# A change to a kernel

A Trainium2 kernel in raw Bass. Each change is traced through the code before it is run; then its result is given, and at the end why.

## The inputs

From the reference program:

~~~python
kernel_name = 'mk_lm_tower_d1_tok_ids512_r4_9efc51'
~~~

The reference program's inputs, by name, type and shape:

~~~text
x: int32 [32, 128]
itok_BS_0_21: int32 [32, 128]
L0_tok_W_embed: float32 [22, 128]
L0_tok_W_proj: float32 [128, 128]
L0_tok_b_proj: float32 [128]
L0_tok_W_gap: float32 [256]
L0_tok_b_gap: float32 [1]
L0_attn_Wq: float32 [8, 16]
L0_attn_Wk: float32 [8, 16]
L0_attn_Wv: float32 [8, 16, 16]
L0_attn_Wm: float32 [128, 128]
L0_ffn_Wg: float32 [128, 8]
L0_ffn_W: float32 [8, 128, 512]
L0_ffn_V: float32 [8, 128, 512]
L0_ffn_W2: float32 [8, 512, 128]
~~~

## The kernel

This version passes the check below. Parts that the changes do not touch are left out, as marked.

~~~python
import concourse.bass as bass
from concourse import mybir
from contextlib import ExitStack
def tower(nc, tok_x, tok_y, we_t, w_proj, b_proj, w_gap, b_gap, iota66, wqk_pl, wv_bd, w_m, w_g, w_up, v_up, w_down,
          eye, below, head_mask, row_consts, rank8, region0, out):
    f32 = mybir.dt.float32
    i32 = mybir.dt.int32
    ALU = mybir.AluOpType
    ACT = mybir.ActivationFunctionType
    AX = mybir.AxisListType
    NB, T, E = 32, 128, 128
    NV = we_t.shape[1]
# ... lines 13 to 29 left out
    with ctx:
        def sb(name, shape, dt=f32):
            return ctx.enter_context(nc.sbuf_tensor(name, shape, dt))
        def pb(name, shape, dt=f32):
            return ctx.enter_context(nc.psum_tensor(name, shape, dt))
        def sem(name):
            return ctx.enter_context(nc.semaphore(name))
# ... lines 37 to 68 left out
        h1 = thf
# ... lines 70 to 95 left out
            at += size
            parts.append(part.rearrange("p (a b c) -> p a b c", b=shape[1], c=shape[2]) if len(shape) == 3
                         else part.rearrange("p (a c) -> p a c", c=shape[1]))
        U, V, M, X, TH, N, C3 = parts
        free = D[:, at - (RING + 3 * ROWS) * H:at]
        tokx = TH[0:V3, SKEW:SKEW + NB * T // H, :].rearrange("p a c -> p (a c)").bitcast(i32)
        toky = free[0:NV, 0:NB * T].bitcast(i32)
        gy = free[0:V3, 0:NB * T // 2].bitcast(bf16)
        ohx, ohy = (free[0:n, NB * T * k // 2:NB * T * (k + 1) // 2].bitcast(bf16) for k, n in ((2, V3), (3, NV)))
        ye = al("ye", [128, H + 2], i32)
        te = al("te", [128, H + 2])
        yz = al("yz", [128, 1], i32)
        tz = al("tz", [128, 1])
        xz = al("xz", [128, 1])
        lz = al("lz", [128, 1])
        mz = al("mz", [128, 1])
        raw_v = al("raw_v", [E, E])
        raw_m = al("raw_m", [E, E])
        raw_below = al("raw_below", [128, 128])
        tokid = al("tokid", [128, NB, 2], i32)
        bgap2 = al("bgap2", [128, 1])
        zt = al("zt", [E, NV])
        gm = al("gm", [NV, NV])
        gpart = al("gpart", [NV, 3, NV], bf16)
        gleft = al("gleft", [NV, 2, NV])
        uv = al("uv", [NV, 2])
        cnt = al("cnt", [NV, 2, 4, NB])
        thr = al("thr", [T, NB, T])
        align.close()
        wup_hi, wup_lo, vup_hi, vup_lo = (
            sb(n, [128, NX, F], fr) for n in ("wup_hi", "wup_lo", "vup_hi", "vup_lo"))
        wdn = sb("wdn", [128, NX, FC, E])
        def parts_of(c):
            kind, e = c // NX, c % NX
            staged = stage[c % 2][:]
            hi, lo = ((wup_hi, wup_lo), (vup_hi, vup_lo))[kind]
            return hi[:, e, :], lo[:, e, :], staged
        h0q = [sb(f"h0q{k}", [T, 4, T]) for k in range(2)]
        gb = sb("gb", [T, 4, T])
        xf = sb("xf", [T, 4, T])
        xb = sb("xb", [T, 4, T])
        stage = [sb(f"stage{k}", [128, F]) for k in range(2)]
        x1 = [sb(f"x1{k}", [T, 4, T]) for k in range(2)]
        xn = [sb(f"xn{k}", [T, 4, T]) for k in range(2)]
        xnt = [sb(f"xnt{k}", [128, 512]) for k in range(2)]
        rden = sb("rden", [128, T])
        heads_sb = sb("heads_sb", [128, 4, T])
        ybuf = sb("ybuf", [T, 4, T])
        ont = [sb(f"ont{k}", [128, 5 * T]) for k in range(2)]
        x3t = sb("x3t", [128, 512])
        sq = [sb(f"sq{k}", [128, 1024]) for k in range(3)]
        pt = [sb(f"pt{k}", [128, 1024]) for k in range(2)]
        qk_hi = sb("qk_hi", [128, 128], fr)
        qk_x = sb("qk_x", [128, 128])
        qk_k = sb("qk_k", [128, 128])
        qs = [sb(f"qs{k}", [128, 128], fr) for k in range(2)]
        kx = [sb(f"kx{k}", [128, 1024], fr) for k in range(2)]
        va = [sb(f"va{k}", [128, 4, NH, 2 * HD]) for k in range(2)]
        pay = [sb(f"pay{k}", [128, 4, 2, ROW]) for k in range(3)]
        st6 = sb("st6", [128, 4, 6])
        mv = sb("mv", [128, 2, 4, 2])
        r1 = sb("r1", [128, 2, 2, 4])
# ... lines 158 to 164 stand in the diff
        ohk = sb("ohk", [128, 2, 4, NX])
        msk = sb("msk", [128, 5, NX], bf16)
        top = sb("top", [128, 2, 4])
        first = sb("first", [128, 4])
        gate = sb("gate", [128, 2, 4])
        rank = sb("rank", [128, 4, NX])
        slotf = sb("slotf", [128, 2, 4])
        slot = sb("slot", [128, NQ, 2, 4], i32)
        tilesf = sb("tilesf", [128, TILES])
        tilf = sb("tilf", [128, 2, TILES])
        past = sb("past", [128, TILES, NX])
        ones8 = sb("ones8", [128, NX])
        xrow = [stage[k // 2][:, ROW * (k % 2):ROW * (k % 2) + ROW] for k in range(4)]
        yrow = [ybuf[:, k, :] for k in range(4)]
        xcol_hi = [sb(f"xcol_hi{k}", [128, T], fr)[:, :] for k in range(2)]
        xcol_lo = [sb(f"xcol_lo{k}", [128, T], fr)[:, :] for k in range(2)]
        act_up = [sq[0][:, F * k:F * k + F] for k in range(2)]
        hid = [sq[1][:, F * k:F * k + F] for k in range(2)]
        hidt = xnt
        dest = sb("dest", [128, 4], i32)
        rowgate = sb("rowgate", [128, 4])
        ya = [sq[q // 2][:, 512 * (q % 2):512 * (q % 2) + 512].rearrange("p (b j) -> p b j", j=T)
              for q in range(NQ - 2)] + [t[:, :, :] for t in x1]
        yb = [t.rearrange("p (b j) -> p b j", j=T) if len(t.shape) == 2 else t for t in
              [pt[0][:, 0:512], pt[0][:, 512:1024], pt[1][:, 0:512], pt[1][:, 512:1024],
               h0q[0][:, :, :], h0q[1][:, :, :], gb[:, :, :], xf[:, :, :]]]
        s_in = sem("s_in")
        s_tok = sem("s_tok")
        s_oh = sem("s_oh")
        s_cnt = sem("s_cnt")
        s_small = sem("s_small")
        s_smallv = sem("s_smallv")
        s_gyp = sem("s_gyp")
        s_gy = sem("s_gy")
        s_thp = sem("s_thp")
        s_thf = sem("s_thf")
        s_thr = sem("s_thr")
        s_th = [sem(f"s_th{c}") for c in range(BLKS)]
        s_gap = sem("s_gap")
        s_edge = sem("s_edge")
        s_init = sem("s_init")
        s_above = sem("s_above")
        s_row = sem("s_row")
        s_weigh = sem("s_weigh")
        s_add = sem("s_add")
        s_lin = sem("s_lin")
        s_diff = sem("s_diff")
        s_coef = sem("s_coef")
        s_ren = sem("s_ren")
        s_lst = [sem(f"s_lst{c}") for c in range(BLKS)]
        s_zm = sem("s_zm")
        s_zl = sem("s_zl")
        s_zd = sem("s_zd")
        s_zp = sem("s_zp")
        s_e2 = sem("s_e2")
        s_out = sem("s_out")
        s_ohy = sem("s_ohy")
        s_tokx = sem("s_tokx")
        s_thw = [sem(f"s_thw{c}") for c in range(BLKS)]
        s_qkh = sem("s_qkh")
        s_stage = [sem(f"s_stage{k}") for k in range(2)]
        s_whi = sem("s_whi")
        s_wlo = sem("s_wlo")
        s_wd = sem("s_wd")
        s_wraw = sem("s_wraw")
        s_sent = sem("s_sent")
        s_rkc = sem("s_rkc")
        s_xcl = sem("s_xcl")
        s_const = sem("s_const")
        s_consts = sem("s_consts")
        s_ldq = [sem(f"s_ldq{q}") for q in range(NQ)]
        s_half = sem("s_half")
        s_h0 = sem("s_h0")
        s_ldx = [sem(f"s_ldx{q}") for q in range(NQ)]
        s_dv = sem("s_dv")
        s_xn = sem("s_xn")
# ... lines 241 to 246 stand in the diff
        s_va = sem("s_va")
        s_qkp = sem("s_qkp")
        s_qk = sem("s_qk")
        s_d = sem("s_d")
        s_sq = sem("s_sq")
        s_mn = sem("s_mn")
        s_p = sem("s_p")
        s_ptp = sem("s_ptp")
        s_pta = sem("s_pta")
        s_ptd = sem("s_ptd")
        s_o = sem("s_o")
        s_num = sem("s_num")
        s_rden = sem("s_rden")
        s_bc = sem("s_bc")
        s_on = sem("s_on")
        s_rp = sem("s_rp")
        s_h1 = sem("s_h1")
        s_x3 = sem("s_x3")
        s_x3c = sem("s_x3c")
        s_x3tp = sem("s_x3tp")
        s_x3t = sem("s_x3t")
        s_lgp = sem("s_lgp")
        s_df = sem("s_df")
        s_ex = sem("s_ex")
        s_msk = sem("s_msk")
        s_rkp = sem("s_rkp")
        s_slot = sem("s_slot")
        s_pay = sem("s_pay")
        s_pad0 = sem("s_pad0")
        s_table = sem("s_table")
        s_counts = sem("s_counts")
        s_padw = sem("s_padw")
        s_xr = [sem(f"s_xr{k}") for k in range(4)]
        s_xc = sem("s_xc")
        s_xcp = sem("s_xcp")
        s_up = sem("s_up")
        s_silu = sem("s_silu")
        s_hid = sem("s_hid")
        s_htp = sem("s_htp")
        s_ht = sem("s_ht")
        s_dn = sem("s_dn")
        s_y = sem("s_y")
        s_dest = sem("s_dest")
        s_ys = [sem(f"s_ys{k}") for k in range(4)]
        s_yl = [sem(f"s_yl{q}") for q in range(NQ)]
        s_fin = sem("s_fin")
        s_sc = [sem(f"s_sc{k}") for k in range(8)]
        block = ctx.enter_context(nc.Block())
        def need(eng, s, n):
            if n > 0:
                eng.wait_ge(s, n)
        def shifted(t, row, rows, second):
            a = t[:, row:row + rows, 0:H]
            return bass.AP(tensor=a.tensor, offset=a.offset, ap=[a.ap[0], [H + 1, rows], [1, second], [1, H]])
        def cells(t, s, lo, hi):
            return t[:, s, lo:hi]
        def span(c, h):
            lo, hi = max(c * ROWS, SKEW * h), min((c + 1) * ROWS, T + SKEW * h)
            return lo, hi
        def lane_rows(t, d, h, lo, hi):
            lo, hi = lo - SKEW * h, hi - SKEW * h
# ... lines 308 to 336 left out
        def pair(piece, n, ahead):
            if 0 <= n + ahead < NB:
                piece(n + ahead)
        def quad(piece, n, ahead):
            if (n + ahead) % 4 == 0 and 0 <= n + ahead < NB:
                piece((n + ahead) // 4)
        def late(piece, n, ahead, by):
            q = (n + ahead) // 4
            if (n + ahead) % 4 == 0 and 0 <= q < NQ - 3:
                piece(q)
            q = (n + ahead + by) // 4
            if (n + ahead + by) % 4 == 0 and NQ - 3 <= q < NQ:
                piece(q)
        def pta(n):
            return n + (n + 1) // 2
        def ptd(n):
            return n // 2
        def at_tile(k):
            return slice(k, k + 1) if isinstance(k, int) else bass.ds(k, 1)
        def round_of(k, c):
            return 16 * (k // 4 + 1) if isinstance(k, int) else (k - c) * 4 + 16
        CHUNKS = 2 * NX
        stored = [128] * (BLKS - 1) + [192]
        @block.sync
        def _(sp):
            sp.dma_start(toky[:], tok_y.partition_broadcast(NV)).then_inc(s_tok, 16)
            sp.dma_start(tokx[:], tok_x.partition_broadcast(V3)).then_inc(s_tokx, 16)
            sp.wait_ge(s_thf, NQ)
            sp.wait_ge(s_thr, NQ)
            for c in range(BLKS):
                lo, hi = c * ROWS, min((c + 1) * ROWS, T)
                sp.dma_start(th_dram[0][:, lo:hi, :].rearrange("b i j -> i b j"), thf[lo:hi, :, :]).then_inc(s_thw[c], 16)
                sp.dma_start(th_dram[1][:, T - hi:T - lo, :].rearrange("b i j -> i b j"),
                             thr[T - hi:T - lo, :, :]).then_inc(s_thw[c], 16)
                sp.wait_ge(s_thw[c], 32)
                sp.wait_ge(s_cnt, 2)
                for h in range(2):
                    lo, hi = span(c, h)
                    for d in range(2):
                        lane = 64 * h + 32 * d
                        sp.dma_start(TH[lane:lane + 32, lo:hi, :],
                                     lane_rows(th_dram, d, h, lo, hi)).then_inc(s_th[c], 16)
            def store_rows(c, first, end):
                for h in range(2):
                    lo, hi = span(c, h)
                    lo, hi = max(lo, c * ROWS + first), min(hi, c * ROWS + end)
                    if lo >= hi:
                        continue
                    at = slot_of(c, lo - c * ROWS + 1)
                    for d in range(2):
                        lanes = slice(64 * h + 32 * d, 64 * h + 32 * d + 32)
                        gauge = M[lanes, at:at + hi - lo, 1:H + 1] if d else N[lanes, lo % RING:lo % RING + hi - lo, :]
                        sp.dma_start(lane_rows(g_dram, d, h, lo, hi), gauge).then_inc(s_lst[c], 16)
                        sp.dma_start(lane_rows(x_dram, d, h, lo, hi),
                                     X[lanes, at:at + hi - lo, 1:H + 1]).then_inc(s_lst[c], 16)
            for c in range(BLKS - 1):
                sp.wait_ge(s_lin, ROWS * (c + 1))
                store_rows(c, 0, ROWS)
            sp.wait_ge(s_lin, STEPS - SKEW)
            store_rows(BLKS - 1, 0, ROWS - SKEW)
            sp.wait_ge(s_lin, STEPS)
            store_rows(BLKS - 1, ROWS - SKEW, ROWS)
            for c in range(BLKS):
                sp.wait_ge(s_lst[c], stored[c])
            def load_gauge(q):
                need(sp, s_hx, q - 1)
                need(sp, s_e2, q)
                b = slice(4 * q, 4 * q + 4)
                sp.dma_start(h0q[q % 2][:], g_dram[0, b].rearrange("b i j -> i b j")).then_inc(s_ldq[q], 16)
                sp.dma_start(gb[:], g_dram[1, b].rearrange("b i j -> i b j")).then_inc(s_ldq[q], 16)
            def load_linear(q):
                need(sp, s_h0, q)
                b = slice(4 * q, 4 * q + 4)
                sp.dma_start(xf[:], x_dram[0, b].rearrange("b i j -> i b j")).then_inc(s_ldx[q], 16)
                sp.dma_start(xb[:], x_dram[1, b].rearrange("b i j -> i b j")).then_inc(s_ldx[q], 16)
            def load_weights(c):
                kind, e = c // NX, c % NX
                need(sp, s_whi, c - 1)
                need(sp, s_wlo, c - 1)
                sp.dma_start(stage[c % 2][:], (w_up, v_up)[kind][e]).then_inc(s_stage[c % 2], 16)
            def load_down(e):
                sp.dma_start(wdn[:, e, :, :], w_down[e].rearrange("(c p) n -> p c n", p=128)).then_inc(s_wd, 16)
            for n in STEPS_OF_ATTENTION:
                quad(load_linear, n, 14)
                quad(load_gauge, n, 17)
                if 0 <= n + 3 < CHUNKS:
                    load_weights(n + 3)
                if CHUNKS <= n < CHUNKS + NX:
                    load_down(n - CHUNKS)
            sp.wait_ge(s_pad0, 2)
            sp.dma_start(xd_dram[NX * REG:NX * REG + 128, :], padt[:]).then_inc(s_padw, 16)
            sp.wait_ge(s_whi, CHUNKS)
            sp.wait_ge(s_wlo, CHUNKS)
            def pad(e):
                sp.wait_ge(s_counts, 1)
                row = sp.value_load(tili[0:1, 2, e:e + 1], min_val=0, max_val=NX * REG)
                sp.dma_start(xd_dram[bass.ds(row, 128), :], padt[:]).then_inc(s_padw, 16)
            def rows_sent(quads, tables):
                for k in range(8):
                    sp.wait_ge(s_sc[k], 16 * quads)
                sp.wait_ge(s_table, tables)
            def load(k, c):
                row = sp.value_load(tili[0:1, 0, bass.ds(k, 1)] if not isinstance(k, int) else tili[0:1, 0, k:k + 1],
                                    min_val=0, max_val=NX * REG)
                if not (isinstance(k, int) and k < 4):
                    sp.wait_ge(s_xcp, k - 3)
                    sp.wait_ge(s_dest, k - 3)
                sp.dma_start(xrow[c], xd_dram[bass.ds(row, 128), :]).then_inc(s_xr[c], 16)
            rows_sent(HALF // 4, 1)
            for k in range(UNROLLED):
                if k == EARLY:
                    rows_sent(NQ, 2)
                    sp.wait_ge(s_padw, 16 * (NX + 1))
                load(k, k % 4)
                if 0 <= k - PADS_AT < NX:
                    pad(k - PADS_AT)
            with sp.Fori(UNROLLED, ROUNDS_END, 4) as t:
                for c in range(4):
                    load(t + c, c)
            for k in range(ROUNDS_END, TILES):
                load(k, k % 4)
            for c in range(4):
                sp.wait_ge(s_ys[c], 16 * len(range(c, TILES, 4)))
            for q in range(NQ):
                b = slice(4 * q, 4 * q + 4)
                y = y_dram.rearrange("(k b t) e -> k t b e", k=2, t=T)
                sp.dma_start(ya[q], y[0][:, b, :]).then_inc(s_yl[q], 16)
                sp.dma_start(yb[q], y[1][:, b, :]).then_inc(s_yl[q], 16)
            for q in range(NQ):
                b = slice(4 * q, 4 * q + 4)
                sp.wait_ge(s_fin, 2 * q + 2)
                sp.dma_start(out[b].rearrange("b i j -> i b j"), h1[:, b, :]).then_inc(s_out, 16)
            sp.wait_ge(s_out, 16 * NQ)
        @block.tensor
        def _(pe):
# ... lines 472 to 506 left out
            def turn_tokens(q):
                pe.wait_ge(s_xn, q + 1)
                need(pe, s_x3t, q - 4)
# ... lines 510 to 512 left out
            def project(q):
                r = q % 2
                pe.wait_ge(s_xnt, q + 1)
                need(pe, s_msk, q - 4)
# ... lines 517 to 520 left out
            def distances(n):
# ... lines 522 to 524 left out
                need(pe, s_sq, n)
# ... lines 526 to 529 left out
            def turn_and_attend(n):
                turned = n - 1
                q, k = turned // 4, turned % 4
                if n < NB:
                    pe.wait_ge(s_p, n + 1)
                    need(pe, s_pta, pta(n))
                    need(pe, s_ptd, ptd(n))
                if n > 0:
                    need(pe, s_pta, pta(n))
                    need(pe, s_ptd, ptd(n))
                    pe.wait_ge(s_va, q + 1)
                    if k == 0:
                        need(pe, s_num, 2 * q)
                    if k == 3:
                        need(pe, s_h1, q)
# ... lines 545 to 572 left out
            def turn_inputs(q):
                pe.wait_ge(s_x3, q + 1)
                pe.wait_ge(s_xnt, min(q + 5, NQ))
                need(pe, s_x3t, q)
# ... lines 577 to 579 left out
            def gate_logits(q):
                pe.wait_ge(s_x3t, q + 1)
                pe.wait_ge(s_qk, min(q + 5, NQ))
                need(pe, s_msk, q)
                need(pe, s_rkc, q)
# ... lines 585 to 660 left out
            for n in STEPS_OF_ATTENTION:
# ... lines 662 to 669 left out
                quad(turn_tokens, n, 8)
                quad(spread, n, -5)
                late(gate_logits, n, -13, 1)
                quad(merge, n, -6)
                quad(turn_inputs, n, -10)
                late(ranks, n, -15, 1)
                quad(project, n, 5)
# ... lines 677 to 688 left out
        def _(act):
# ... lines 690 to 744 left out
            def root(k, c, n):
# ... lines 746 to 748 left out
                nc.scalar.activation(r1[:, c, 0:n, :], lnv[:, c, 0:n, :], ACT.Exp, scale=-0.5).then_inc(s_root, 1)
            rounds = [0]
            def posterior(q):
                act.wait_ge(s_e2, q + 1)
                nc.scalar.activation(h0q[q % 2][:], h0q[q % 2][:], ACT.Exp).then_inc(s_half, 1)
# ... lines 754 to 761 left out
            def tokens_high(q):
                act.wait_ge(s_xntp, q + 1)
                need(act, s_qkp, q - 1)
                nc.scalar.activation(xnt[q % 2][:], ps[:, 0, :], ACT.Copy).then_inc(s_xnt, 1)
            def values(q):
                need(act, s_o, 4 * q - 4)
                act.wait_ge(s_xn, q + 1)
# ... lines 769 to 774 left out
            def qk_high(q):
                act.wait_ge(s_qkp, q + 1)
                need(act, s_qk, q)
                nc.scalar.activation(qk_hi[:], ps[:, 2, 0:T], ACT.Copy).then_inc(s_qkh, 1)
            def square(n):
                act.wait_ge(s_d, n + 1)
                need(act, s_ptp, n - 2)
# ... lines 782 to 789 left out
            def turned(n):
                act.wait_ge(s_ptp, n + 1)
                need(act, s_o, n - 1)
# ... lines 793 to 795 left out
            def numerators(q):
                act.wait_ge(s_o, 4 * q + 4)
                need(act, s_rp, q - 1)
                nc.scalar.activation(ont[q % 2][:, 0:4 * T], ps[:, 7, :], ACT.Copy).then_inc(s_num, 1)
                nc.scalar.activation(ont[q % 2][:, 4 * T:5 * T], ps[:, 1, 0:T], ACT.Copy).then_inc(s_num, 1)
            def copy_inputs(q):
                act.wait_ge(s_x3, q + 1)
                need(act, s_sent, q - 2)
                nc.scalar.activation(pay[q % 3][:, :, 1, 0:E], pay[q % 3][:, :, 0, 0:E], ACT.Copy).then_inc(s_x3c, 1)
            def inputs(q):
                act.wait_ge(s_x3tp, q + 1)
                need(act, s_lgp, q)
# ... lines 808 to 840 left out
            for n in STEPS_OF_ATTENTION:
                pair(square, n, 2)
                quad(qk_high, n, 4)
                pair(exponentials, n, 1)
                pair(turned, n, 0)
                quad(numerators, n, -4)
                quad(root_second, n, -8)
                quad(tokens_high, n, 7)
                quad(copy_inputs, n, -10)
                quad(inputs, n, -11)
                quad(root_first, n, 10)
                quad(posterior, n, 13)
                quad(values, n, 2)
                quad(gates, n, -15)
# ... lines 855 to 857 left out
                    columns(0, 0)
                k = n - START
                if 0 <= k < UNROLLED:
                    act_tile(k, k % 4, head=True)
            with act.Fori(UNROLLED, ROUNDS_END, 4) as t:
                for c in range(4):
                    act_tile(t + c, c)
            for k in range(ROUNDS_END, TILES + 1):
                act_tile(k, k % 4, tail=max(0, k - TILES + 2))
        @block.gpsimd
        def _(pool):
            pool.memset(padt[:], 0.0).then_inc(s_pad0, 1)
            pool.wait_ge(s_pad0, 1)
            pool.memset(padt[:, E:E + 1], float(2 * NB * T)).then_inc(s_pad0, 1)
            pool.iota(tili[:, 3, 0:TILES], [[1, TILES]], base=0, channel_multiplier=0)
            pool.memset(ones_sb[:], 1.0).then_inc(s_consts, 1)
            pool.iota(tokid[:], [[T, NB], [NB * T, 2]], base=0, channel_multiplier=1).then_inc(s_consts, 1)
            pool.memset(M[:, :, 0:1], NEG)
            pool.memset(X[:, :, 0:1], X0)
            pool.memset(X[:, 0, 1:H + 1], X0)
            pool.memset(spread_sb[:], 0.0)
            pool.memset(ones_f[:], 1.0).then_inc(s_init, 1)
            pool.wait_ge(s_init, 1)
            for j in range(8):
                pool.memset(spread_sb[:, j, j::8], 1.0)
            pool.memset(M[0:64, 0, 1:H + 1], NEG)
            pool.memset(M[0:64, 0, 0:1], 0.0)
            pool.memset(TH[0:64, T:STEPS, :], 0.0).then_inc(s_init, 1)
            pool.wait_ge(s_init, 2)
            pool.memset(M[64:128, 0, 1:H + 1], 0.0)
            pool.memset(TH[64:128, 0, :], 0.0)
            pool.memset(TH[64:128, 1, :], -NEG).then_inc(s_init, 1)
            for i in range(BLKS):
                for k in range(ROWS):
                    s, at = i * ROWS + k, slot_of(i, k)
                    n = N[:, s % RING, :]
                    pool.wait_ge(s_add, i * ADDS + k + 1)
                    pool.tensor_tensor(C3[:, k, 0:2, :], shifted(M, at, 1, 2),
                                       bass.AP(tensor=n.tensor, offset=n.offset,
                                               ap=[n.ap[0], [H, 1], [0, 2], [1, H]]),
                                       ALU.subtract).then_inc(s_diff, 1)
                    pool.tensor_tensor(C3[:, k, 2, :], M[:, at + 1, 0:H], n, ALU.subtract).then_inc(s_diff, 1)
            for c in range(BLKS):
                pool.wait_ge(s_lst[c], stored[c])
            pool.memset(msk[:, 4, :], 0.0)
            for r in range(2):
                pool.memset(va[r][:], 0.0).then_inc(s_consts, 1)
            pool.wait_ge(s_const, 16 * 10)
            for k in range(4):
                eye = eye_sb[:, 2 * k:2 * k + 1]
                of_heads = bass.AP(tensor=eye.tensor, offset=eye.offset, ap=[eye.ap[0], [32, 4], [1, 2], [0, HD]])
                m = pool.tensor_copy(heads_sb[:, k, :].rearrange("p (c j d) -> p c j d", j=2, d=HD), of_heads)
            m.then_inc(s_consts, 1)
            def send(q, pairs):
                pool.wait_ge(s_slot, q + 1)
                pool.wait_ge(s_x3c, q + 1)
                pool.wait_ge(s_pay, q + 1)
                for k in pairs:
                    for j in range(2):
                        pool.indirect_dma_start(xd_dram, bass.IndirectOffsetOnAxis(slot[:, q, j, k:k + 1], 0),
                                                pay[q % 3][:, k, j, :], None).then_inc(s_sc[2 * k + j], 16)
            def send_two(q):
# ... lines 920 to 925 stand in the diff
                for k in range(8):
                    pool.wait_ge(s_sc[k], 16 * q + 16)
                pool.engine_nop().then_inc(s_sent, 1)
            def scatter(k, c):
                pool.wait_ge(s_dest, k + 1)
                pool.wait_ge(s_y, k + 1)
                pool.nop(nofuse=True)
# ... lines 933 to 938 stand in the diff
                k = n - START - 3
                if k >= 0:
                    scatter(k, k % 4)
            for k in range(UNROLLED - 3, UNROLLED):
                scatter(k, k % 4)
            with pool.Fori(UNROLLED, ROUNDS_END, 4) as t:
                for c in range(4):
                    scatter(t + c, c)
            for k in range(ROUNDS_END, TILES):
                scatter(k, k % 4)
        @block.vector
        def _(dve):
            chain = [0]
            def link(ins):
                chain[0] += 1
                ins.then_inc(s_dv, 1)
                dve.wait_ge(s_dv, chain[0])
            V_ = nc.vector
            dve.wait_ge(s_small, 1)
            V_.tensor_scalar(zt[:], ps[:, 0, 0:NV], bproj_sb[:, 0:1], None, ALU.add).then_inc(s_smallv, 1)
            dve.wait_ge(s_in, 16 * 6)
            dve.wait_ge(s_tok, 16)
            V_.tensor_scalar(ohy[:], toky[:], iota_sb[0:NV, 0:1], None, ALU.is_equal).then_inc(s_ohy, 1)
            dve.wait_ge(s_small, 2)
            V_.tensor_copy(uv[:], ps[0:NV, 2, 0:2])
            link(V_.tensor_copy(gm[:], ps[0:NV, 1, 0:NV]))
            link(V_.tensor_copy(gpart[:, 0, :], gm[:]))
            link(V_.tensor_tensor(gleft[:, 0, :], gm[:], gpart[:, 0, :], ALU.subtract))
            link(V_.tensor_copy(gpart[:, 1, :], gleft[:, 0, :]))
            link(V_.tensor_tensor(gleft[:, 1, :], gleft[:, 0, :], gpart[:, 1, :], ALU.subtract))
            V_.tensor_copy(gpart[:, 2, :], gleft[:, 1, :]).then_inc(s_smallv, 1)
            dve.wait_ge(s_tokx, 16)
            V_.tensor_scalar(ohx[:], tokx[:], iota_sb[:, 0:1], None, ALU.is_equal).then_inc(s_oh, 1)
            dve.wait_ge(s_ohy, 1)
            V_.reduce_sum(cnt[:, 1, 0, :], ohy[:, :].rearrange("p (b i) -> p b i", i=T), AX.X).then_inc(s_cnt, 1)
            for q in range(8):
                dve.wait_ge(s_thf, q + 1)
                V_.tensor_copy(thr[:, 4 * q:4 * q + 4, :],
                               ps[:, q, :].rearrange("p (b j) -> p b j", j=T)[:, :, ::-1]).then_inc(s_thr, 1)
            dve.wait_ge(s_oh, 1)
            V_.reduce_sum(cnt[:, 0, 0, :], ohx[0:NV, :].rearrange("p (b i) -> p b i", i=T), AX.X).then_inc(s_cnt, 1)
            dve.wait_ge(s_cnt, 2)
            for k in range(1, 4):
                m = V_.tensor_copy(cnt[:, :, k, :], cnt[:, :, 0, :])
            m.then_inc(s_cnt, 1)
            link(V_.tensor_scalar(bgap2[:], bgap_sb[:], -2.0, None, ALU.mult))
            dve.wait_ge(s_small, 3)
            V_.tensor_scalar(n2a[:], ps[:, 0, 0:1], -2.0 / T, bgap2[:, 0:1], ALU.mult, ALU.add).then_inc(s_gap, 1)
            dve.wait_ge(s_consts, 2)
            V_.tensor_copy(tokf[:], tokid[:])
            V_.tensor_copy(run[:, 0, :], region_sb[:]).then_inc(s_consts, 1)
            dve.wait_ge(s_gap, 1)
            dve.wait_ge(s_init, 3)
            dve.wait_ge(s_consts, 3)
            def row(t, s):
                return cells(t, s, 1, H + 1)
            for i in range(BLKS):
                def best_from_above(k):
                    at = slot_of(i, k)
                    need(dve, s_row, i * ROWS + k)
                    if k == 0:
                        need(dve, s_ren, 4 * i)
                    nc.vector.scalar_tensor_tensor(above(k), cells(M, at, 0, H), n2a[:, 0:1], row(M, at),
                                                   ALU.add, ALU.max).then_inc(s_above, 1)
                def weigh(k):
                    at = slot_of(i, k)
                    need(dve, s_lin, i * ROWS + k)
                    dve.wait_ge(s_coef, 2 * (i * ROWS + k + 1))
                    if k == 0:
                        need(dve, s_ren, 4 * i)
                    x = shifted(X, at, 1, 2)
                    x = bass.AP(tensor=x.tensor, offset=x.offset, ap=[x.ap[0], x.ap[2], x.ap[3]])
                    nc.vector.tensor_tensor(U[:, k % 2], x, weights_of(i * ROWS + k)[:, 0:2, :], ALU.mult).then_inc(s_weigh, 1)
# ... lines 1012 to 1036 left out
                def sum_of_row(k):
# ... lines 1038 to 1041 left out
                    nc.vector.tensor_tensor_scan(row(X, at), weights_of(i * ROWS + k)[:, 2, :], V[:, k % 2, :], cells(X, at, 0, 1),
                                                 ALU.mult, ALU.add).then_inc(s_lin, 1)
# ... lines 1044 to 1054 left out
                if i < BLKS - 1:
# ... lines 1056 to 1063 left out
                    nc.vector.tensor_scalar(te[:], ye[:], -float(X0_BITS), LN2 / ONE, ALU.add, ALU.mult).then_inc(s_ren, 1)
                    nc.vector.tensor_scalar(from_row(X, 2).bitcast(i32), from_row(X, 0).bitcast(i32), MANTISSA, X0_BITS,
                                            ALU.bitwise_and, ALU.bitwise_or).then_inc(s_ren, 1)
                    dve.wait_ge(s_ren, 4 * i + 2)
                    nc.vector.tensor_tensor(from_row(M, 2), from_row(M, 0), te[:], ALU.add).then_inc(s_ren, 1)
            z = slot_of(BLKS - 1, ROWS)
            ends = slice(64, 96)
            dve.wait_ge(s_lin, STEPS)
            V_.tensor_scalar(xz[ends, :].bitcast(i32), X[ends, z, H:H + 1].bitcast(i32), MANTISSA, X0_BITS,
                             ALU.bitwise_and, ALU.bitwise_or).then_inc(s_zm, 1)
            V_.tensor_scalar(yz[ends, :], X[ends, z, H:H + 1].bitcast(i32), EXPONENT, None,
                             ALU.bitwise_and).then_inc(s_zm, 1)
            dve.wait_ge(s_zm, 2)
            link(V_.tensor_scalar(tz[ends, :], yz[ends, :], -float(X0_BITS), LN2 / ONE, ALU.add, ALU.mult))
            link(V_.scalar_tensor_tensor(mz[ends, :], tz[ends, :], n2a[ends, 0:1], M[ends, z, H:H + 1], ALU.add, ALU.add))
            dve.wait_ge(s_zl, 1)
            total = lz[ends, 0:1]
            V_.scalar_tensor_tensor(zdiag[ends, :],
                                    bass.AP(tensor=total.tensor, offset=total.offset, ap=[total.ap[0], [0, NB]]),
                                    mz[ends, 0:1], eye_sb[ends, ends], ALU.add, ALU.mult).then_inc(s_zd, 1)
            def over(a, n):
                return bass.AP(tensor=a.tensor, offset=a.offset, ap=[a.ap[0], a.ap[1], [0, n]])
            def each(a, n):
                return bass.AP(tensor=a.tensor, offset=a.offset, ap=[a.ap[0], [0, n], a.ap[1]])
            dve.wait_ge(s_zp, 1)
            link(V_.tensor_scalar(nvt[:], ps[:, 0, 0:NB], -1.0, LNX0, ALU.mult, ALU.add))
            def log_posterior(q):
                h = h0q[q % 2]
                dve.wait_ge(s_ldq[q], 32)
                for k in range(4):
                    m = V_.scalar_tensor_tensor(h[:, k, :], h[:, k, :], nvt[:, 4 * q + k:4 * q + k + 1],
                                                gb[:, k, ::-1], ALU.add, ALU.add)
                m.then_inc(s_e2, 1)
            def posterior(q):
                h = h0q[q % 2]
                dve.wait_ge(s_ldx[q], 32)
                link(V_.scalar_tensor_tensor(xf[:], xf[:], 1.0 / X0, xb[:, :, ::-1], ALU.mult, ALU.mult))
                dve.wait_ge(s_half, q + 1)
                V_.tensor_tensor(h[:], xf[:], h[:], ALU.mult).then_inc(s_h0, 1)
            def moments(c, src):
                for k in range(4):
                    m = V_.bn_stats(st6[:, k, :], src(k))
                link(m)
                for k in range(4):
                    m = V_.bn_aggr(mv[:, c, k, :], st6[:, k, :])
                link(m)
                m = V_.tensor_scalar(var[:, c, 0, :], mv[:, c, :, 1], EPS, None, ALU.add)
                if c == 0:
                    link(m)
                    m = V_.scalar_tensor_tensor(var[:, 0, 1, :], var[:, 0, 0, :], EPS, mv[:, 0, :, 1], ALU.mult, ALU.add)
                m.then_inc(s_var, 1)
            rounds = [0]
            def inverse_roots(c, n):
                y, r, t = var[:, c, 0:n, :], r1[:, c, 0:n, :], nwt[:, 0:n, :]
                rounds[0] += 1
                dve.wait_ge(s_root, rounds[0])
                link(V_.scalar_tensor_tensor(t, r, -0.5, r, ALU.mult, ALU.mult))
                link(V_.tensor_tensor(t, t, y, ALU.mult))
                link(V_.scalar_tensor_tensor(r, t, 1.5, r, ALU.add, ALU.mult))
            def first_moments(q):
                dve.wait_ge(s_h0, q + 1)
                moments(0, lambda k: h0q[q % 2][:, k, :])
# ... lines 1126 to 1143 stand in the diff
                link(V_.scalar_tensor_tensor(qk_x[:], qk_hi[:].bitcast(f32), rowc_sb[:, 0:1], ps[:, 2, 0:T],
                                             ALU.mult, ALU.add))
                V_.tensor_scalar(qs[q % 2][:], qk_x[:], rowc_sb[:, 1:2], rowc_sb[:, 2:3], ALU.mult, ALU.add)
                link(V_.tensor_scalar(qk_k[:], qk_x[:], rowc_sb[:, 3:4], rowc_sb[:, 4:5], ALU.mult, ALU.add))
                V_.tensor_tensor(kx[q % 2][:].rearrange("p (h s) -> p h s", s=T), each(qk_k[:], NH),
                                 over(mask_sb[:], T), ALU.mult).then_inc(s_qk, 1)
            def nearest(n):
                dve.wait_ge(s_sq, n + 1)
                need(dve, s_p, n - 2)
                V_.tensor_reduce(mn[:, n % 3, :], sq[n % 3][:].rearrange("p (h s) -> p h s", s=T), AX.X, ALU.min).then_inc(s_mn, 1)
            def turned(n):
                if n % 2:
                    dve.wait_ge(s_ptp, n + 1)
                    need(dve, s_o, n - 1)
                    V_.tensor_copy(pt[n % 2][:, 512:1024], ps[:, 6, :]).then_inc(s_ptd, 1)
            def denominators(q):
                dve.wait_ge(s_num, 2 * q + 1)
                need(dve, s_bc, q)
                V_.reciprocal(rden[:], ont[q % 2][:, 0:T]).then_inc(s_rden, 1)
            def normalise(q):
                dve.wait_ge(s_bc, q + 1)
# ... lines 1165 to 1170 stand in the diff
            def second_moments(q):
                dve.wait_ge(s_h1, q + 1)
                moments(1, lambda k: h1[:, 4 * q + k, :])
            def second_norms(q):
                inverse_roots(1, 1)
                need(dve, s_sent, q - 2)
                for k in range(4):
                    m = V_.tensor_scalar(pay[q % 3][:, k, 0, 0:E], h1[:, 4 * q + k, :], mv[:, 1, k, 0:1], r1[:, 1, 0, k:k + 1],
                                         ALU.subtract, ALU.mult)
                m.then_inc(s_x3, 1)
            def pick(src, k):
                link(V_.tensor_reduce(top[:, k, :], src, AX.X, ALU.max))
                link(V_.tensor_tensor(eq[:], src, over(top[:, k, :], NX), ALU.is_equal))
                link(V_.tensor_tensor(eq[:], eq[:], each(rank8_sb[:], 4), ALU.mult))
                link(V_.tensor_reduce(first[:], eq[:], AX.X, ALU.max))
                link(V_.tensor_tensor(ohk[:, k], each(rank8_sb[:], 4), over(first[:], NX), ALU.is_equal))
            def logits():
                return ps[:, 2, 256:288].rearrange("p (b e) -> p b e", e=NX)
            def choose_first(q):
                dve.wait_ge(s_lgp, q + 1)
                pick(logits(), 0)
            def choose_second(q):
                link(V_.scalar_tensor_tensor(lg2[:], ohk[:, 0], -1e30, logits(), ALU.mult, ALU.add))
                pick(lg2[:], 1)
                V_.tensor_tensor(msk[:, 0:4, :], ohk[:, 0], ohk[:, 1], ALU.add).then_inc(s_msk, 1)
                V_.tensor_tensor(gate[:, 0, :], top[:, 1, :], top[:, 0, :], ALU.subtract).then_inc(s_df, 1)
            def read_ranks(q):
                dve.wait_ge(s_rkp, q + 1)
                dve.wait_ge(s_qkh, min(q + 6, NQ))
                need(dve, s_rkc, q)
                V_.tensor_tensor(rank[:], ps[:, 2, 320:320 + 4 * NX].rearrange("p (b e) -> p b e", e=NX), each(run[:, q, :], 4), ALU.add)
                V_.tensor_tensor(run[:, q + 1, :], ps[:, 2, 320 + 4 * NX:320 + 5 * NX], run[:, q, :], ALU.add).then_inc(s_rkc, 1)
            def places(q):
                dve.wait_ge(s_rkc, q + 1)
                both = ohk[:, :, :, :].rearrange("p j b e -> p j (b e)")
                link(V_.tensor_tensor(both, both, each(rank[:].rearrange("p b e -> p (b e)"), 2), ALU.mult))
                link(V_.tensor_reduce(slotf[:], ohk[:], AX.X, ALU.add))
                V_.tensor_copy(slot[:, q], slotf[:]).then_inc(s_slot, 1)
            def gate_weights(q):
                V_.tensor_copy(pay[q % 3][:, :, :, E:E + 1].rearrange("p b j o -> p b (j o)"), tokf[:, 4 * q:4 * q + 4, :])
                weights = [pay[q % 3][:, :, j, E + 1:ROW].rearrange("p b o -> p (b o)") for j in range(2)]
                dve.wait_ge(s_ex, q + 1)
                if q < NQ - 3:
                    link(V_.tensor_scalar(gate[:, 0, :], gate[:, 1, :], 1.0, None, ALU.add))
                    link(V_.reciprocal(weights[0], gate[:, 0, :]))
                    V_.tensor_tensor(weights[1], weights[0], gate[:, 1, :], ALU.mult).then_inc(s_pay, 1)
                else:
                    V_.tensor_scalar(weights[0], gate[:, 1, :], -0.5, 0.5, ALU.mult, ALU.add)
                    V_.tensor_scalar(weights[1], gate[:, 1, :], 0.5, 0.5, ALU.mult, ALU.add).then_inc(s_pay, 1)
            def weights_low(c):
                hi, lo, staged = parts_of(c)
                dve.wait_ge(s_whi, c + 1)
                V_.tensor_tensor(lo, staged, hi.bitcast(f32), ALU.subtract).then_inc(s_wlo, 1)
            counts, tiles, ends, jump, done, starts = (tl[:, k, :] for k in range(6))
            def tile_experts(first, count):
                at = slice(0, count)
                link(V_.tensor_tensor_scan(ends, ones8[:], tiles, 0.0, ALU.mult, ALU.add))
                link(V_.tensor_tensor(past[:, at, :], over(tilesf[:, at], NX), each(ends, count), ALU.is_ge))
                link(V_.tensor_reduce(tilf[:, 0, at], past[:, at, 0:NX - 1], AX.X, ALU.add))
                V_.tensor_copy(tili[:, 1, first:first + count], tilf[:, 0, at])
            def tile_jumps(gap, count):
                at = slice(0, count)
                link(V_.tensor_tensor(past[:, at, :], past[:, at, :], each(gap, count), ALU.mult))
                link(V_.tensor_reduce(tilf[:, 1, at], past[:, at, :], AX.X, ALU.add))
            def early_counts():
# ... lines 1236 to 1242 left out
                link(V_.tensor_scalar(jump, tiles, -1.0, float(REG // 128), ALU.mult, ALU.add))
            def early_tiles():
# ... lines 1245 to 1248 left out
                V_.tensor_scalar(tili[:, 0, at], tilf[:, 1, at], 128.0, None, ALU.mult).then_inc(s_table, 1)
            def early_done():
                link(V_.tensor_tensor(starts, ends, tiles, ALU.subtract))
                link(V_.tensor_scalar(starts, starts, -1.0, float(EARLY), ALU.mult, ALU.add))
# ... lines 1253 to 1259 left out
            def other_counts():
                link(V_.tensor_copy(tiles, tili[:, 2, 2 * NX:3 * NX]))
                link(V_.tensor_tensor(tiles, tiles, done, ALU.subtract))
                link(V_.tensor_scalar(jump, tiles, -1.0, float(REG // 128), ALU.mult, ALU.add))
# ... lines 1264 to 1267 left out
            def other_rows():
# ... lines 1269 to 1271 left out
                V_.tensor_scalar(tili[:, 0, EARLY:TILES], tilf[:, 1, at], 128.0, float(NX * REG),
                                 ALU.mult, ALU.min).then_inc(s_table, 1)
            def hidden(k, c):
# ... lines 1275 to 1278 left out
                V_.tensor_tensor(hid[c % 2], act_up[c % 2], ps[:, 4, :], ALU.mult).then_inc(s_hid, 1)
# ... lines 1280 to 1291 left out
            def gated(k, c):
# ... lines 1293 to 1295 left out
                V_.tensor_scalar(yrow[c], ps[:, 7, 0:E], rowgate[:, c:c + 1], None, ALU.mult).then_inc(s_y, 1)
# ... lines 1297 to 1305 left out
            for n in STEPS_OF_ATTENTION:
                pair(nearest, n, 2)
                quad(normalise, n, -6)
                late(read_ranks, n, -16, 1)
                quad(queries_keys, n, 4)
                quad(residual, n, -7)
                late(second_moments, n, -7, -1)
                quad(log_posterior, n, 15)
                pair(turned, n, 0)
                quad(second_norms, n, -9)
                late(choose_first, n, -14, 1)
                quad(choose_second, n, -14)
                quad(first_norms, n, 9)
                quad(posterior, n, 11)
                quad(first_moments, n, 10)
                quad(denominators, n, -4)
                late(places, n, -16, 1)
                quad(gate_weights, n, -16)
# ... lines 1324 to 1339 left out
            for q in range(NQ):
                b = slice(4 * q, 4 * q + 4)
                dve.wait_ge(s_yl[q], 32)
                V_.tensor_tensor(h1[:, b, :], h1[:, b, :], ya[q], ALU.add).then_inc(s_fin, 1)
                dve.wait_ge(s_fin, 2 * q + 1)
                V_.tensor_tensor(h1[:, b, :], h1[:, b, :], yb[q], ALU.add).then_inc(s_fin, 1)
# ... lines 1346 to 1396 left out
~~~

## The check

Each version is built for the chip and then run in the instruction-level simulator with its race detector on. The run must end, and the outputs must be finite and agree with the reference within bounds. A version can fail by a data race, a semaphore race, a deadlock, NaN or inf, wrong values, a read of memory that it has not written, or a refusal by the build. The simulator fills memory that was never written with NaN and refuses most reads of bytes that still belong to an earlier tile. The race detector takes semaphore waits and drains, with what follows from them, as order. Queue order serves between TensorE's matmuls and transposes, except in the row-tile case below; on another engine it does not order a compute instruction's write after an earlier compute instruction's read, whatever the distance. It also counts as data races, when nothing orders them, two engines on one PSUM bank and 32-partition quadrant, reads included; two matmuls from different row tiles of one tiling mode into one bank and quadrant; and two Pool instructions in which different Q7 cores both read or both write the same 16 partitions, the cores being counted from each operand's start partition. A wait on an engine's compute instruction covers its earlier compute instructions. Most reads of SBUF or PSUM bytes last written under another tensor's name are refused, padding included.

## Change 1, to the kernel above

~~~diff
--- before.py
+++ after.py
@@ -158,7 +158,7 @@
         var = sb("var", [128, 2, 2, 4])
         lnv = sb("lnv", [128, 2, 2, 4])
         nwt = sb("nwt", [128, 2, 4])
-        hs = sb("hs", [128, 2, 4])
+        hs = sb("hs", [128, 2, 2, 4])
         mn = sb("mn", [128, 3, NH])
         lg2 = sb("lg2", [128, 4, NX])
         eq = sb("eq", [128, 4, NX])
@@ -241,6 +241,7 @@
         s_var = sem("s_var")
         s_lnv = sem("s_lnv")
         s_root = sem("s_root")
+        s_hs = sem("s_hs")
         s_hx = sem("s_hx")
         s_xntp = sem("s_xntp")
         s_xnt = sem("s_xnt")
@@ -920,6 +921,12 @@
                 send(q, (0, 1))
             def send_others(q):
                 send(q, (2, 3))
+            def inputs_normed(q):
+                pool.wait_ge(s_hs, q + 1)
+                for k in range(4):
+                    m = pool.tensor_scalar(h1[:, 4 * q + k, :], h0q[q % 2][:, k, :], hs[:, q % 2, 0, k:k + 1],
+                                           hs[:, q % 2, 1, k:k + 1], ALU.mult, ALU.add)
+                m.then_inc(s_hx, 1)
             def sent(q):
                 if q + 3 >= NQ:
                     return
@@ -933,6 +940,7 @@
                 pool.indirect_dma_start(y_dram, bass.IndirectOffsetOnAxis(dest[:, c:c + 1], 0), yrow[c], None,
                                         bounds_check=2 * NB * T - 1, oob_is_err=False).then_inc(s_ys[c], 16)
             for n in STEPS_OF_ATTENTION:
+                quad(inputs_normed, n, 9)
                 quad(sent, n, -18)
                 quad(send_two, n, -16)
                 quad(send_others, n, -17)
@@ -1126,18 +1134,15 @@
             def first_norms(q):
                 h = h0q[q % 2]
                 inverse_roots(0, 2)
-                V_.tensor_scalar(hs[:, 0, :], r1[:, 0, 0, :], 1.0, None, ALU.add)
-                link(V_.scalar_tensor_tensor(hs[:, 1, :], mv[:, 0, :, 0], -1.0, r1[:, 0, 0, :], ALU.mult, ALU.mult))
+                need(dve, s_hx, q - 1)
+                V_.tensor_scalar(hs[:, q % 2, 0, :], r1[:, 0, 0, :], 1.0, None, ALU.add)
+                V_.scalar_tensor_tensor(hs[:, q % 2, 1, :], mv[:, 0, :, 0], -1.0, r1[:, 0, 0, :], ALU.mult, ALU.mult).then_inc(s_hs, 1)
                 need(dve, s_va, q - 1)
                 need(dve, s_xntp, q - 1)
                 for k in range(4):
                     m = V_.tensor_scalar(xn[q % 2][:, k, :], h[:, k, :], mv[:, 0, k, 0:1], r1[:, 0, 1, k:k + 1],
                                          ALU.subtract, ALU.mult)
                 m.then_inc(s_xn, 1)
-                for k in range(4):
-                    m = V_.tensor_scalar(h1[:, 4 * q + k, :], h[:, k, :], hs[:, 0, k:k + 1], hs[:, 1, k:k + 1],
-                                         ALU.mult, ALU.add)
-                m.then_inc(s_hx, 1)
             def queries_keys(q):
                 dve.wait_ge(s_qkh, q + 1)
                 need(dve, s_d, 4 * q - 4)
@@ -1165,6 +1170,7 @@
                 V_.tensor_tensor(ont[q % 2][:, T:5 * T], ont[q % 2][:, T:5 * T], ps[:, 1, :], ALU.mult).then_inc(s_on, 1)
             def residual(q):
                 dve.wait_ge(s_rp, q + 1)
+                dve.wait_ge(s_hx, q + 1)
                 b = slice(4 * q, 4 * q + 4)
                 V_.tensor_tensor(h1[:, b, :], h1[:, b, :], ps[:, 1, :].rearrange("p (b j) -> p b j", j=T),
                                  ALU.add).then_inc(s_h1, 1)
~~~

### Trace

1. The hunks, in order.
- `hs` grows from [128, 2, 4] to [128, 2, 2, 4], 32 more bytes per partition. Its new dimension is q % 2.
- New semaphore `s_hs`.
- New Pool function `inputs_normed(q)`. It waits `s_hs` >= q+1, reads `h0q[q % 2]` and `hs[:, q % 2]`, writes `h1[:, 4q..4q+3, :]`, and increments `s_hx`.
- The Pool loop calls it with `quad(inputs_normed, n, 9)`, first in each step.
- `first_norms(q)` on DVE gains `need(dve, s_hx, q - 1)`. It writes `hs[:, q % 2]` without a link and increments `s_hs`. It loses the `h1` writes and the `s_hx` increment.
- `residual(q)` gains `dve.wait_ge(s_hx, q + 1)`.

2. Legality of the new Pool instruction. Inputs and output are fp32 in SBUF: `h0q`, `hs` and `h1` (`h1 = thf`, which SP also moves by DMA to DRAM). No PSUM operand appears, so the rule that GpSimd cannot touch PSUM is met. The scalars are [128, 1] slices of one dtype. All operands start at partition 0, so core k reads and writes its own 16 partitions. No objection arises here.

3. Is `hs` complete when Pool reads it? The first write, `V_.tensor_scalar(hs[:, q % 2, 0, :], ...)`, has no increment. The second carries `.then_inc(s_hs, 1)`, and a wait on it covers the earlier DVE instruction. For q=0 Pool waits for 1 and for q=7 it waits for 8. The read is ordered after both writes.

4. Is `hs` overwritten too early? The slot for q=2 is that of q=0. `need(dve, s_hx, q - 1)` waits for 1, meaning `inputs_normed(0)` has finished. For q=7 it waits for 6, so q=5 has finished. The slot reuse is safe.

5. The removed link also ordered the reads of `mv` and `r1`. The xn instructions read `mv[:, 0]` and `r1[:, 0, 1]`, made visible by the links in `moments` and `inverse_roots`. The next write of `mv[:, 0]` comes in `moments` after `link(m)` on bn_stats, which covers everything earlier on DVE. The next ACT write of `r1` is in `root`, whose waits are left out. The DVE increment of `s_var` in the next `first_moments` follows these reads in any case. Nothing printed fails here.

6. Consumers of `h1`. `residual(q)` adds in place and now waits for `s_hx` >= q+1, which orders it after Pool's write. `second_moments` waits `s_h1`, after residual. The old users of `thf` include the SP DMAs that copy it out. SP waits each `s_thw[c]` to 32 before the later stores, and Pool waits every `s_lst[c]` before its loop. Those reads are therefore finished. Any other readers of `thf` would lie in left-out lines.

7. The meaning of `s_hx` has changed, so its waits need checking. The printed one outside DVE is in `load_gauge(q)` on SP:
`need(sp, s_hx, q - 1)`, `need(sp, s_e2, q)`, then `sp.dma_start(h0q[q % 2][:], ...)`.
This DMA overwrites the buffer that quad q-2 used. Formerly the increment sat on the last DVE instruction of `first_norms(q-2)`, so it covered the xn reads of `h` as well. It now sits on Pool. Pool has waited only for `s_hs`, and DVE raises `s_hs` before the four instructions `V_.tensor_scalar(xn[q % 2][:, k, :], h[:, k, :], ...)`. Does anything else order those reads before the DMA?

8. Run by hand for q=2. `quad(load_gauge, n, 17)` fires at n = -9. `first_norms(0)` fires at n = -9, as does `inputs_normed(0)`.
- DVE: writes `hs[:, 0]`, `s_hs` = 1, then xn[0] from `h0q[0]` four times, then `s_xn` = 1.
- Pool: waits `s_hs` >= 1, writes `h1[:, 0:4]`, `s_hx` = 1. It never waits on `s_xn`.
- SP: waits `s_hx` >= 1 and `s_e2` >= 2, then writes `h0q[0]`.
`s_e2` = 2 comes from `log_posterior(1)`, run at n = -11, two steps before `first_norms(0)` on DVE. It says nothing of the xn reads.

9. Other SP waits before that DMA. The latest `load_linear` is q'=1 at n = -10, which waits `s_h0` >= 1. `posterior(0)` at n = -11 gives that, again before `first_norms(0)`. `load_weights` starts at n = -3, so its `s_wlo` wait comes too late. No printed SP wait follows from `s_xn`. The four DVE reads of `h0q[0]` and the DMA write of `h0q[0]` are unordered.

10. A middle trip, q=4: the DMA into `h0q[0]` at n = -1 waits `s_hx` >= 3 and `s_e2` >= 4. `log_posterior(3)` ran at n = -3, and `first_norms(2)` runs at n = -1. The `load_weights` waits by then ask for at most `s_wlo` >= 0 (c-1 with c=1 at n = -2), and `need` skips zero. The hole is the same. For q=7, at n = 11, the `s_wlo` waits might cover it, depending on left-out call sites, but the early trips suffice.

11. Can the cycle of waits block? Pool's `inputs_normed(q)` at n = 4q-9 needs DVE's same-step `first_norms(q)`. That needs `s_hx` >= q-1, from Pool at n = 4q-17. `residual(q)` at n = 4q+7 needs Pool at 4q-9. `sent(q)` at 4q+18 follows the sends at 4q+16 and 4q+17. Each of these waits points to the same or an earlier step, and no printed loop closes.

12. Weighing. The values would probably come out right in time, because Pool's work and the DMA latency outlast four short DVE instructions. The detector, however, does not take such timing as order, and `s_hx` no longer covers the xn reads of `h0q`. The forecast is a data race between SP's gauge load for quad 2 and DVE's reads in `first_norms(0)`. It is present on every schedule and no earlier fault was found.

Verdict before the run: it fails with a data race (chance of passing: 7 in 100).

### Result

The version failed with a data race.

~~~text
RaceCondition: Single-core race (core 0)
WRITE(h0q0) without proper synchronization with prior op READ(h0q0) which is DVE instruction #740, but this WRITE is only synchronized with DVE instructions through #739. The current op is SDMA packets on HWDGE queue of SP (qSPDynamicHW) engines 0,1,2,3,4,5,6,7,8,9,10,11,12,13,14,15 (#84 on engine 0).
Prior Instruction I-10365 : DVE TensorScalarPtr out=[dt.float32@xn0_set:[[512, 128], [1, 128]]] in=[dt.float32@h0q0_set:[[512, 128], [1, 128]], dt.float32@mv_set:[[16, 128], [1, 1]], dt.float32@r1_set+4:[[16, 128], [1, 1]]] op0=AluOpType.subtract reverse0=False op1=AluOpType.mult reverse1=False apply_transpose=False is_tensor_scalar_addr=False is_scalar_tensor_tensor=False is_tensor_tensor_scan=False negate_second_output=False 
Current Instruction I-163 :  SP DMACopy wait:S[s_e2]>=2 out=[dt.float32@h0q0_set:[[512, 128], [128, 4], [1, 128]]] in=[dt.float32@g_dram_set+131072:[[128, 128], [16384, 4], [1, 128]]] queue=qSPDynamicHW mode=Copy oob_is_err=True cce_op=AluOpType.bypass single_packet=False ant_dge_precooked=True  update:S[s_ldq2]+=16
~~~

## Trying a fix

Steps 7 and 8 found this. Current I-163 is load_gauge(2): s_ldq2, source offset 131072 = 8 x 16384. Prior I-10365, DVE #740, is xn's k = 0 read; #739 is the preceding s_hs instruction. SP needs s_xn beside s_hx, covering both readers.

~~~diff
--- before.py
+++ after.py
@@ -402,4 +402,5 @@
             def load_gauge(q):
                 need(sp, s_hx, q - 1)
+                need(sp, s_xn, q - 1)
                 need(sp, s_e2, q)
                 b = slice(4 * q, 4 * q + 4)
~~~

Before load_gauge(q), s_xn >= q-1 covers all four DVE reads of quad q-2, while s_hx covers Pool's. The old s_hx increment came after the same s_xn increment, so the new wait closes no new cycle, and it takes no memory or semaphore. A second race on h1, mv or r1 through a left-out line, hidden by this early stop, is the remaining risk; the printed orders make it small. Chance of passing: 88 in 100.

The patched version passed the check.

The pass confirms that `s_xn` supplied the missing order and that no second race appears in the simulator; the patched version was not run on a chip. The patch cures the fault. Pool keeps its `h1` work, and the DMA again waits for the reads it waited for before the change. A wait for `s_xn` >= q+1 in `inputs_normed(q)`, before the instruction that raises `s_hx`, would also order the reads before the DMA; that form was not run.

## Why change 1 failed

The deciding rule is from the check: a wait on an engine's compute instruction covers that instruction and its engine's earlier compute instructions, not later ones. Before the change, `s_hx` was raised by DVE's last `h1` instruction, which came after the four xn reads, so `need(sp, s_hx, q - 1)` protected them.

A chip has the same hole (not run): the Trainium skill's architecture overview calls unsynchronised access to the same memory a real hazard. From q=2 on, `need(dve, s_va, q - 1)` and `need(dve, s_xntp, q - 1)` also stand between `s_hs` and the reads, so the delay is not bounded by short instructions.

The trace in hindsight. The forecast of a data race was right. Step 7 decided it by asking what `s_hx` still covers once Pool raises it, and steps 8 and 9 named the exact pair. Step 12's view that the values "would probably come out right in time" is a guess that no run shows; it looks only at four instructions, while for q >= 2 two DVE waits can precede them. Steps 5, 6 and 10 leave points to left-out lines. The patched version's pass settles for the simulator that the `hs` slots, the order on `h1` and the waits of steps 3 to 6 and 11 hold.

To carry over. When work moves to another engine together with its semaphore increment, list every wait on that semaphore and every access the old increment covered through its engine's earlier instructions. Accesses left on the old engine after the new hand-off signal need a wait that covers them before another engine reuses their buffer, unless another wait already orders them.
